# A change to a kernel

A Trainium2 kernel in raw Bass. Each change is traced through the code before it is run; then its result is given, and at the end why.

## The inputs

From the reference program:

~~~python
kernel_name = 'mk_gnn_resnorm_d1_gnn_r8_849a8b'
_drawn_inputs = setup_inputs
def setup_inputs(seed: int=0):
    np.random.seed(seed)
    _w = jnp.asarray
    def _rec_inputs():
        import jax
        import jax.numpy as jnp
        _gk = jax.random.key(seed)
        x = -0.0005121 + 1.001 * jax.random.normal(jax.random.fold_in(_gk, 1), (12500, 32), jnp.float32)
        src = jax.random.randint(jax.random.fold_in(_gk, 2), (400000,), 0, 12500, jnp.int32)
        dst = jax.random.randint(jax.random.fold_in(_gk, 3), (400000,), 0, 12500, jnp.int32)
        _o = jnp.argsort(dst, stable=True)
        src = src[_o]
        dst = dst[_o]
        edge_attr_32 = -9.77346e-05 + 0.999888 * jax.random.normal(jax.random.fold_in(_gk, 12), (400000, 32), jnp.float32)
        return (x, src, dst, edge_attr_32)
    x, src, dst, edge_attr_32 = _rec_inputs()
    def _L0_gnn_setup():
        import jax, jax.numpy as jnp
        import numpy as np
        N_NODES = 12500
        N_EDGES = 200000
        D = 32
        key = jax.random.key(seed)
        k1, k2, k3, k4, k5 = jax.random.split(key, 5)
        node_inputs = jax.random.normal(k1, (N_NODES, D), dtype=jnp.float32)
        edge_inputs = jax.random.normal(k2, (N_EDGES, D), dtype=jnp.float32)
        src = jax.random.randint(k3, (N_EDGES,), 0, N_NODES, dtype=jnp.int32)
        dst = jax.random.randint(k4, (N_EDGES,), 0, N_NODES, dtype=jnp.int32)
        lim = 1.0 / np.sqrt(D)
        W = jax.random.uniform(k5, (D, D), minval=-lim, maxval=lim, dtype=jnp.float32)
        b = jnp.zeros((D,), dtype=jnp.float32)
        eps = jnp.zeros((1,), dtype=jnp.float32)
        return {'node_inputs': node_inputs, 'edge_inputs': edge_inputs, 'src': src, 'dst': dst, 'W': W, 'b': b, 'eps': eps}
    _L0_gnn_all = _L0_gnn_setup()
    _L0_gnn_in = {k: v for k, v in _L0_gnn_all.items() if k in ('W', 'b', 'eps')}
    del _L0_gnn_all
    return {'x': x, 'src': src, 'dst': dst, 'edge_attr_32': edge_attr_32, 'L0_gnn_W': _L0_gnn_in['W'], 'L0_gnn_b': _L0_gnn_in['b'], 'L0_gnn_eps': _L0_gnn_in['eps']}
def setup_inputs(seed=0):
    import zlib
    import numpy as np
    out = dict(_drawn_inputs(seed))
    spreads = {'L0_gnn_b': (0.0, 0.708)}
    factors = {}
    for name, (base, spread) in spreads.items():
        noise = np.random.default_rng([zlib.crc32(name.encode()), seed]).standard_normal(out[name].shape)
        drawn = base * np.exp(spread * noise) if base else spread * noise
        out[name] = jnp.asarray(drawn.astype(out[name].dtype))
    for name, factor in factors.items():
        out[name] = (out[name] * factor).astype(out[name].dtype)
    return out
~~~

## The kernel

This version passes the check below. Parts that the changes do not touch are left out, as marked.

~~~python
import concourse.bass as bass
from concourse import mybir
from collections import namedtuple
from contextlib import ExitStack
Step = namedtuple("Step", "s u inside turns")
P = 128
PARTS = 3
def gnn_kernel(nc, x, src, dst, edge, weight, bias, eps, out):
    F32, I32, BF16 = mybir.dt.float32, mybir.dt.int32, mybir.dt.bfloat16
    F16, U16 = mybir.dt.float16, mybir.dt.uint16
    ALU, ACT, AX = mybir.AluOpType, mybir.ActivationFunctionType, mybir.AxisListType
    NODES, D = x.shape
    EDGES = src.shape[0]
    LOOK = 7
    POOLED = 7
    TILES = LOOK + POOLED
    SHORT = EDGES // P % TILES
    BATCH, FIRST = P * TILES, P * SHORT
    ROWS = (EDGES - FIRST) // BATCH
    BATCHES = ROWS + 1
    RING = 4
    ROW = TILES * D
    EVEN = 32
    BUCKETS = EVEN
    SUBS = NODES // (P * EVEN)
    SPLIT = SUBS * P * EVEN
    REST = NODES - SPLIT
    KEPT = -(-REST // EVEN)
    HALF = P // 2
    CAP = HALF - KEPT
    SLOTS = BUCKETS * CAP
    COLS = P * LOOK
    SIDE = P // D
    GROUPS = EVEN // 2
    KEYS = GROUPS // SIDE
    BLOCKS = (SUBS + 1) * EVEN
    FOUND = SIDE * D
# ... lines 38 to 43 stand in the diff
    PAD = NODES + WINDOW
    FOUND_PARTS = PARTS * D
    SPANS = 2
# ... lines 47 to 53 stand in the diff
    NP = 125
    NEAR = 4
    NT = NODES // (NP * NEAR)
    OGROUP = 4
    ROUNDS_OUT = [(0, NT % OGROUP)] + [(t, OGROUP) for t in range(NT % OGROUP, NT, OGROUP)]
    LN_EPS = 1e-5
    ZRING = 4
# ... lines 61 to 76 left out
    x_v = x.rearrange("(t p i) f -> p t (i f)", p=NP, i=NEAR)
# ... lines 78 to 85 left out
    with ctx:
        def sb(name, shape, dt=F32):
            return ctx.enter_context(nc.sbuf_tensor(name, shape, dt))
        def ps(name, cols=512):
            return ctx.enter_context(nc.psum_tensor(name, [P, cols], F32))
# ... lines 91 to 97 stand in the diff
        xparts = sb("xparts", [P, BLOCKS, PARTS, D], BF16)
        oh1_store = sb("oh1", [P, SUBS * EVEN * D * 2], BF16)
        oh2 = sb("oh2", [P, KEYS, COLS], BF16)
# ... lines 101 to 127 stand in the diff
        base_first = sb("base_first", [P, 1])
        base_row = sb("base_row", [1, SPANS, BATCHES], I32)
        iota = sb("iota", [P, P], F16)
        lane_blocks = sb("lane_blocks", [P, KEYS, P], F16)
# ... lines 132 to 135 left out
        before = sb("before", [P, P], F16)
        ones = sb("ones", [P, P], F16)
        ident = sb("ident", [P, P])
        ident_half = sb("ident_half", [P, P], F16)
        aggX = sb("aggX", [P, PAD])
# ... lines 141 to 146 left out
        zeros = sb("zeros", [P, 1])
# ... lines 148 to 165 left out
        found = ps("found", 2 * 512)
        ranks = ps("ranks")
        win = ps("win")
# ... lines 169 to 175 stand in the diff
        keys_i = keys[:, :, :].rearrange("p s c -> p (s c)").bitcast(I32)
        iota_i = keys_i[:, 0:P]
        lanes_i = keys_i[:, P:P + KEYS]
        lane_bits = keys_i[:, P + KEYS:P + KEYS + 2]
        xT = [found[:, 0:512], found[:, 512:1024]]
        zT = l1
# ... lines 182 to 190 stand in the diff
        index_loaded = [sem(f"index_loaded{s}") for s in range(RING)]
        edges_loaded = [sem(f"edges_loaded{s}") for s in range(RING)]
        rows_gathered = [sem(f"rows_gathered{s}") for s in range(RING)]
        gathers_started = sem("gathers_started")
        sums_ready = sem("sums_ready")
# ... lines 196 to 198 left out
        win_added = [sem(f"win_added{g}") for g in range(SPANS)]
        ob_ready = sem("ob_ready")
        ranks_ready = sem("ranks_ready")
        counts_ready = sem("counts_ready")
        rank_ready = sem("rank_ready")
# ... lines 204 to 210 stand in the diff
        key_written = sem("key_written")
        slots_loaded = [sem(f"slots_loaded{s}") for s in range(2)]
        keys_loaded = [sem(f"keys_loaded{s}") for s in range(RING)]
# ... lines 214 to 223 left out
        picked_ready = sem("picked_ready")
# ... lines 225 to 228 left out
        nodes_ready = sem("nodes_ready")
        nodes_turned = sem("nodes_turned")
        nodes_taken = [sem(f"nodes_taken{h}") for h in range(2)]
        x_high = sem("x_high")
        x_rest = sem("x_rest")
        x_mid = sem("x_mid")
        dst_loaded = sem("dst_loaded")
        dst_first_loaded = sem("dst_first_loaded")
        x_loaded = sem("x_loaded")
        zeros_ready = sem("zeros_ready")
        aggX_cleared = sem("aggX_cleared")
# ... lines 240 to 247 left out
        ones_ready = sem("ones_ready")
# ... lines 249 to 252 left out
        xT_ready = sem("xT_ready")
        x_copied = sem("x_copied")
# ... lines 255 to 286 left out
        def has(st, ahead, count):
            return st.inside or 0 <= st.s + ahead < count
        def slot_of(st, ahead, n):
            return (st.u + ahead) % n
# ... lines 291 to 296 left out
        def row_of(m):
            return (m - 1) % BATCHES if isinstance(m, int) else m - 1
        def wait_count(eng, semaphore, count):
            if not (isinstance(count, int) and count <= 0):
                eng.wait_ge(semaphore, count)
        def messages(slot, n):
            return msg[slot][:, 0:n * D].rearrange("p (j f) -> p j f", f=D)
        def spans_of(n):
            return [range(0, min(n, POOLED)), range(POOLED, n)][:1 if n <= POOLED else SPANS]
        def gathered(slot, use):
            return use * (16 * POOLED) + (16 * SHORT if slot == 0 else 16 * POOLED)
# ... lines 308 to 314 stand in the diff
            return store[:, 0:n].rearrange("p (o c) -> p o c", o=1).to_broadcast([P, tiles, n])
        def lanes_of(b, times, n):
            return lane_blocks[:, b:b + 1, 0:n].to_broadcast([P, times, n])
# ... lines 318 to 323 left out
        def turned_sources(k):
            return l1[k][:, :].rearrange("p (t b) -> p t b", t=2)
        def turned_nodes(k):
            return found[:, (k % 2) * 512:(k % 2 + 1) * 512].rearrange("p (t b) -> p t b", t=2)
# ... lines 328 to 332 left out
        def z_of(k):
            return z[k % ZRING][0:NP, 0:ROUNDS_OUT[k][1] * P]
        def sq_of(k):
# ... lines 336 to 342 stand in the diff
        def _(sp):
            for h, b0, b1 in HALF_ROWS:
                sp.dma_start(src_rows[0:b1 - b0, h, :], looked_rows[b0:b1, :]).then_inc(src_loaded[h], 16)
            sp.dma_start(index[0][:, 0:SHORT], src_first).then_inc(index_loaded[0], 16)
            for b in range(1, RING):
                sp.dma_start(index[b][:, :], src_pooled[b - 1]).then_inc(index_loaded[b], 16)
            for h, b0, b1 in HALF_ROWS:
                sp.dma_start(dst_rows[0:b1 - b0, h, :], dst_rows_v[b0:b1, :]).then_inc(dst_loaded, 16)
            sp.dma_start(dst_first_sb[:, 0:SHORT], dst_first).then_inc(dst_first_loaded, 16)
            sp.dma_start(dst_first_sb[:, SHORT:SHORT + 1], dst[0:1].rearrange("(a b) -> a b", a=1).to_broadcast([P, 1])).then_inc(dst_first_loaded, 16)
            for r in range(P // D):
                sp.dma_start(w_rep[:, r * D:(r + 1) * D], weight).then_inc(weights_loaded, 16)
            sp.dma_start(scale[:, :], eps.rearrange("(a b) -> a b", a=1).to_broadcast([P, 1])).then_inc(small_loaded, 16)
            sp.dma_start(bias_row[:, :, :], bias.rearrange("(a o f) -> a o f", a=1, o=1).to_broadcast([1, SIDE, D])).then_inc(small_loaded, 16)
            def load_index(st):
                if has(st, 4, BATCHES) and not (isinstance(st.s, int) and st.s + 4 < RING):
                    slot, use = slot_of(st, 4, RING), uses(st, 4)
# ... lines 360 to 449 left out
        def _(dve):
            own_steps = [0]
            def own(ins):
                own_steps[0] += 1
                ins.then_inc(setup_step, 1)
                dve.wait_ge(setup_step, own_steps[0])
            nc.vector.memset(kept_stage, 0.0).then_inc(stage_cleared, 1)
            nc.vector.memset(zeros[:, :], 0.0).then_inc(zeros_ready, 1)
            nc.vector.memset(ones[:, :].bitcast(U16), 0x3C00)
            nc.vector.memset(one_row[:, :], 1.0)
# ... lines 460 to 466 stand in the diff
            nc.vector.tensor_copy(win_iota, iota_i[:, 0:WINDOW])
            own(nc.vector.tensor_copy(lanes[:, :], lanes_i))
            own(nc.vector.tensor_scalar(lane_bits[:, 1:2], lanes_i[:, 0:1], D - 1, None, ALU.bitwise_and))
            own(nc.vector.tensor_copy(lane_feature[:, :], lane_bits[:, 1:2]))
            nc.vector.tensor_scalar(fold[:, :], iota_i[:, 0:D], lane_feature[:, 0:1], None, ALU.is_equal)
            nc.vector.tensor_copy(lane_blocks[:, :, :], lanes[:, :].rearrange("p (b o) -> p b o", o=1).to_broadcast([P, KEYS, P]))
            nc.vector.tensor_scalar(minus_lanes[:, :], lanes[:, :], -1.0, None, ALU.mult)
            nc.vector.tensor_scalar(kept_rows[:, :], iota_i[:, 0:HALF], lanes[:, 0:1], float(CAP), ALU.subtract, ALU.is_equal)
            nc.vector.tensor_scalar(before[:, :], iota_i, lanes[:, 0:1], None, ALU.is_gt)
            nc.vector.tensor_scalar(ident_half[:, :], iota_i, lanes[:, 0:1], None, ALU.is_equal)
# ... lines 477 to 505 stand in the diff
            describe(slice(0, EARLY))
            def split_x():
                groups = [(x_stage[:, j * EVEN:(j + 1) * EVEN, :], xparts[:, j * EVEN:(j + 1) * EVEN, :, :]) for j in range(SUBS)]
                groups.append((kept_stage, xparts[0:KEPT, SUBS * EVEN:BLOCKS, :, :]))
                for g, (stage, parts) in enumerate(groups):
                    dve.wait_ge(x_high, g + 1)
                    nc.vector.tensor_tensor(stage, stage, parts[:, :, 0, :], ALU.subtract).then_inc(x_rest, 1)
                for g, (stage, parts) in enumerate(groups):
                    dve.wait_ge(x_mid, g + 1)
                    done = nc.vector.tensor_tensor(parts[:, :, 2, :], stage, parts[:, :, 1, :], ALU.subtract)
                done.then_inc(xparts_ready, 1)
            def prepare_weights():
# ... lines 518 to 528 left out
                for i in range(NEAR):
                    at = slice(i * D, (i + 1) * D)
                    done = nc.vector.scalar_tensor_tensor(wx[at, at], wb[at, :], scale[at, 0:1], ident_c[at, :], ALU.mult, ALU.add)
                done.then_inc(wb_ready, 1)
            def place_nodes():
                dve.wait_ge(dst_loaded, 32)
                for h, b0, b1 in HALF_ROWS:
                    for g in range(SPANS):
                        last = nc.vector.tensor_copy(base_col[0:b1 - b0, h, g:g + 1], dst_rows[0:b1 - b0, h, g * P * POOLED:g * P * POOLED + 1])
                own(last)
                for h, b0, b1 in HALF_ROWS:
                    for g, n in (0, P * POOLED), (P * POOLED, P * LOOK):
                        nc.vector.tensor_scalar(rel_rows[0:b1 - b0, h, g:g + n], dst_rows[0:b1 - b0, h, g:g + n],
# ... lines 542 to 558 stand in the diff
                    r = st.s + 3
                    wait_count(dve, products_ready, r)
                    nc.vector.tensor_tensor(ob[:, :, :], count_up(rank_iota, LOOK, BUCKETS), each(of_row(bucket, r), LOOK, BUCKETS),
                                            ALU.is_equal).then_inc(ob_ready, 1)
            def count_before(st):
                if has(st, 2, ROWS):
# ... lines 565 to 597 stand in the diff
                    r, two = st.s + 1, slot_of(st, 1, 2)
# ... lines 599 to 608 stand in the diff
                    r, four = st.s, slot_of(st, 0, RING)
                    if b == 0:
                        if isinstance(r, int) and r == 0:
                            dve.wait_ge(sources_cast, 2)
                        dve.wait_ge(keys_loaded[four], uses(st, 0) * 16 + 16)
# ... lines 614 to 632 stand in the diff
                    dve.wait_ge(picked_ready, (st.s - 1) * SIDE + (k + 1))
# ... lines 634 to 653 stand in the diff
                if has(st, 0, BATCHES):
                    m = st.s
# ... lines 656 to 700 stand in the diff
                        take_sources(slice(EARLY, ROWS)).then_inc(sources_taken, 1)
# ... lines 702 to 712 stand in the diff
            dve.wait_ge(win_added[0], BATCHES)
            dve.wait_ge(win_added[1], ROWS)
            own(nc.vector.tensor_scalar(bad[:, :], bad[:, :], float(CAP), None, ALU.is_ge))
            own(nc.vector.scalar_tensor_tensor(bad[:, :], rel_max[:, :], float(WINDOW), bad[:, :], ALU.is_ge, ALU.add))
            nc.vector.scalar_tensor_tensor(bad[:, :], rel_min[:, :], 0.0, bad[:, :], ALU.is_lt, ALU.add).then_inc(bad_ready, 1)
            dve.wait_ge(bad_summed, 1)
            nc.vector.tensor_copy(far_flag[:, :], ranks[0:1, 0:1]).then_inc(flag_ready, 1)
            dve.wait_ge(flag_ready, 1)
            reach = dve.value_load(far_flag[0:1, 0:1], min_val=0, max_val=P * 3)
            with dve.If(reach >= 1):
                nc.vector.memset(aggX[0:SUMS, :], 0.0).then_inc(far_added, 1)
# ... lines 724 to 743 left out
            for k in range(len(ROUNDS_OUT) + 1):
# ... lines 745 to 748 left out
                if k >= 1:
# ... lines 750 to 754 left out
                    nc.vector.tensor_tensor(nodes_of(y_sb[:, t0:t0 + per, :].rearrange("p t c -> p (t c)")), nodes_of(z_of(k - 1)),
                                            rstd[:, t].rearrange("p (n o) -> p n o", o=1).to_broadcast([NP, per * NEAR, D]),
                                            ALU.mult).then_inc(out_ready, 1)
        @block.scalar
        def _(act):
            for j in range(SUBS):
                act.dma_start(x_stage[:, j * EVEN:(j + 1) * EVEN, :].rearrange("p b f -> p (b f)"), x_even[j]).then_inc(stage_loaded[j], 16)
            act.wait_ge(stage_cleared, 1)
# ... lines 763 to 772 stand in the diff
                        act.wait_ge(stage_loaded[j], 16)
                    else:
                        act.wait_ge(x_rest, j + 1)
                    nc.scalar.copy(xparts[:, j * EVEN:(j + 1) * EVEN, part, :], x_stage[:, j * EVEN:(j + 1) * EVEN, :]).then_inc(done, 1)
                if part == 0:
                    act.wait_ge(stage_loaded[SUBS], 32)
                else:
# ... lines 780 to 795 stand in the diff
                    act.wait_ge(l1_ready, r * KEYS + some.stop)
                    wait_count(act, blocks_looked, (r - 1) * KEYS + some.stop)
                    nc.scalar.copy(table[:, some, :], l1_all[:, :].rearrange("p (k c) -> p k c", k=KEYS)[:, some, 0:PARTS * FOUND]).then_inc(table_ready, 1)
            def copy_slots(st):
                if has(st, 2, ROWS):
                    r, two = st.s + 2, slot_of(st, 2, 2)
                    wait_count(act, slots_written, (r - 1) * 16)
                    act.wait_ge(slots_ready, r + 1)
                    nc.scalar.copy(slot_row[:, two, :], slot_ps).then_inc(slots_copied, 1)
            def relu(st):
                if has(st, 0, BATCHES):
                    m, slot = st.s, slot_of(st, 0, RING)
                    n = tiles_of(m)
                    act.wait_ge(sums_ready, m + 1)
                    wait_count(act, win_ready, m)
                    nc.scalar.activation(relus[:, 0:n, :], messages(slot, n), ACT.Relu).then_inc(relu_ready, 1)
            def square_slots(st):
                if has(st, 1, ROWS):
                    r, two = st.s + 1, slot_of(st, 1, 2)
                    act.wait_ge(slots_loaded[two], pair_uses(st, 1) * 16 + 16)
# ... lines 816 to 827 stand in the diff
                    r, four = st.s, slot_of(st, 0, RING)
                    if b == DVE_KEYS:
                        if isinstance(r, int) and r == 0:
# ... lines 831 to 833 left out
                    nc.scalar.activation(oh2[:, b, :], keys[:, four, :], ACT.Square, bias=minus_lanes[:, b:b + 1]).then_inc(keys_squared, 1)
            def mark_keys(st):
                if has(st, 0, ROWS):
                    act.wait_ge(keys_squared, (st.s + 1) * (KEYS - DVE_KEYS))
                    at = oh2[:, DVE_KEYS:KEYS, :]
                    nc.scalar.activation(at, at, ACT.Relu, scale=-2.0, bias=1.0).then_inc(oh2_act_ready, 1)
            def step(st):
                if not st.inside and st.s == 0:
                    for k in range(1, TILES // 2, 2):
                        take_nodes(nc.scalar.copy, act, k)
                for b in range(DVE_KEYS, KEYS):
# ... lines 845 to 862 stand in the diff
            reach = act.value_load(far_flag[0:1, 0:1], min_val=0, max_val=P * 3)
            with act.If(reach >= 1):
# ... lines 865 to 889 left out
        def _(pe):
            pe.wait_ge(ident_ready, 1)
            pe.wait_ge(ones_ready, 1)
            for h, b0, b1 in HALF_ROWS:
                pe.wait_ge(sources_cast, h + 1)
                for t in range(LOOK):
# ... lines 896 to 903 stand in the diff
                    for i in range(n):
                        last = nc.tensor.transpose(xT_round(k)[:, i * NP:(i + 1) * NP], x_sb[:, t0 + i, :], ident[0:NP, 0:NP])
# ... lines 906 to 912 stand in the diff
                    for t in range(2):
                        j = 2 * k + t
                        at = j if j < POOLED else j - POOLED
                        for h, b0, b1 in HALF_ROWS:
                            span = rel_rows[0:b1 - b0, h, :].rearrange("b (g p t) -> b g t p", g=SPANS, t=LOOK)[:, j // POOLED, at, :]
                            last = nc.tensor.matmul(turned_nodes(k)[:, t, b0:b1], span, ident_half[0:b1 - b0, 0:b1 - b0], start=True, stop=True)
                    last.then_inc(nodes_turned, 1)
                pe.wait_ge(wb_ready, 1)
                for g in range(SPANS):
                    for h, b0, b1 in HALF_ROWS:
                        last = nc.tensor.matmul(win[0:1, g * ROWS + b0:g * ROWS + b1], base_col[0:b1 - b0, h, g:g + 1], ident[0:b1 - b0, 0:b1 - b0], start=True, stop=True)
                last.then_inc(bases_spread, 1)
# ... lines 925 to 955 left out
            def look_in_table(st, b):
                if has(st, 0, ROWS):
                    r = st.s
                    if b == 0:
                        wait_count(pe, picked_ready, r * SIDE)
                    if b < DVE_KEYS:
                        pe.wait_ge(oh2_ready, r * DVE_KEYS + (b + 1))
                    else:
                        pe.wait_ge(oh2_act_ready, r + 1)
                    pe.wait_ge(table_ready, r * 2 + b * 2 // KEYS + 1)
                    marks = oh2[:, b, :].rearrange("p (e t) -> p t e", t=LOOK)
                    for t in range(LOOK):
                        for n in range(PARTS):
                            last = nc.tensor.matmul(
                                found[:, t * FOUND:(t + 1) * FOUND], marks[:, t, :],
                                table[:, b, n * FOUND:(n + 1) * FOUND],
                                start=(b == 0 and n == 0 and t % FOUND_BANK == 0), stop=(b == KEYS - 1 and n == PARTS - 1),
                                skip_group_check=True)
                    last.then_inc(blocks_looked, 1)
            def sum_tiles(n):
                for g, tiles in enumerate(spans_of(n)):
                    for j in tiles:
                        last = nc.tensor.matmul(win_sums(g), relus[:, j, :], onehots[:, j, :], start=(j == tiles.start), stop=(j == tiles.stop - 1))
                return last
            def sum_batch(st):
                if has(st, -1, BATCHES):
# ... lines 982 to 984 left out
                    wait_count(pe, win_added[0], m)
                    wait_count(pe, win_added[1], m - 1)
# ... lines 987 to 989 left out
            def count_ranks(st):
                if has(st, 3, ROWS):
                    r = st.s + 3
# ... lines 993 to 1000 stand in the diff
                    r = st.s + 2
                    pe.wait_ge(placed_ready, r + 1)
                    wait_count(pe, slots_copied, r)
                    for t in range(LOOK):
                        last = nc.tensor.matmul(slot_ps, placed[:, t, :], in_slot[:, t, :], start=(t == 0), stop=(t == LOOK - 1))
                    last.then_inc(slots_ready, 1)
            def step(st):
                look_in_buckets(st)
# ... lines 1009 to 1022 stand in the diff
            pe.wait_ge(bad_ready, 1)
            nc.tensor.matmul(ranks[0:1, 0:1], bad[:, :], one_col[:, :], start=True, stop=True).then_inc(bad_summed, 1)
# ... lines 1025 to 1074 left out
~~~

## The check

Each version is built for the chip and then run in the instruction-level simulator with its race detector on. The run must end, and the outputs must be finite and agree with the reference within bounds. A version can fail by a data race, a semaphore race, a deadlock, NaN or inf, wrong values, a read of memory that it has not written, or a refusal by the build. The simulator fills memory that was never written with NaN and refuses most reads of bytes that still belong to an earlier tile.

## Change 1, to the kernel above

~~~diff
--- before.py
+++ after.py
@@ -38,6 +38,7 @@
     FOUND_BANK = 512 // FOUND
     RUN = 2 * CAP
     DVE_SUBS = SUBS - 1
+    SHARED = 2 * RUN
     DVE_KEYS = KEYS - 2
     WINDOW = 40
     WINDOWS = -(-NODES // WINDOW)
@@ -47,7 +48,7 @@
     SUMS = SPANS * D
     CLEARS = 4
     TURNS = [(0, 2), (2, 4), (4, POOLED)]
-    EARLY = 8
+    EARLY, CHUNK = 8, 72
     HEAD, FROM, TO = 4, -3, ROWS + 3
     ROUNDS = (ROWS - 3 - HEAD) // RING
     TAIL = HEAD + ROUNDS * RING
@@ -91,7 +92,7 @@
         def sem(name):
             return ctx.enter_context(nc.semaphore(name))
         index = [sb(f"index{s}", [P, POOLED], I32) for s in range(RING)]
-        rows_all = sb("rows_all", [P, RING * POOLED * D])
+        rows_all = sb("rows_all", [P, RING * ROW])
         msg = [sb(f"msg{s}", [P, max(ROW, OGROUP * NP)]) for s in range(RING)]
         relus = sb("relus", [P, TILES, D])
         onehots = sb("onehots", [P, TILES, WINDOW])
@@ -101,27 +102,23 @@
         slots = sb("slots", [P, 2, SLOTS], F16)
         keys = sb("keys", [P, RING, COLS], F16)
         table = sb("table", [P, KEYS, PARTS * FOUND], BF16)
-        bucket = sb("bucket", [P, ROWS, LOOK], F16)
-        place = sb("place", [P, ROWS, LOOK], F16)
-        key_base = sb("key_base", [P, ROWS, LOOK], F16)
+        bucket = sb("bucket", [P, LOOK, ROWS], F16)
+        place = sb("place", [P, LOOK, ROWS], F16)
+        key_base = sb("key_base", [P, LOOK, ROWS], F16)
         ob = sb("ob", [P, LOOK, BUCKETS], F16)
         counts = sb("counts", [P, LOOK, BUCKETS], F16)
-        rank = sb("rank", [P, LOOK], F16)
         key = sb("key", [P, 2, LOOK], F16)
         in_slot = sb("in_slot", [P, LOOK, CAP], F16)
         placed = sb("placed", [P, LOOK, BUCKETS], F16)
         slot_row = sb("slot_row", [BUCKETS, 2, CAP], F16)
         mask = sb("mask", [P, 2, LOOK, SIDE], F16)
-        picked = sb("picked", [P, LOOK, D])
-        side = sb("side", [P, ROWS, LOOK], F16)
-        twins = sb("twins", [P, ROWS, LOOK], F16)
-        alike = sb("alike", [P, 64, LOOK], F16)
+        side = sb("side", [P, LOOK, ROWS], F16)
         lane_feature = sb("lane_feature", [P, 1])
         fold = sb("fold", [P, D])
-        rel = sb("rel", [P, BATCHES, TILES], F16)
+        rel = sb("rel", [P, TILES, BATCHES], F16)
         src_f = sb("src_f", [P, 2, COLS])
-        src_sb = sb("src_sb", [P, ROWS, LOOK], I32)
-        bits_store = sb("bits", [P, 64, LOOK], I32)
+        src_sb = sb("src_sb", [P, LOOK, ROWS], I32)
+        bits_store = sb("bits", [P, LOOK, CHUNK], I32)
         dst_rows = sb("dst_rows", [P, 2, BATCH], I32)
         dst_first_sb = sb("dst_first_sb", [P, SHORT + 1], I32)
         base_col = sb("base_col", [P, 2, SPANS])
@@ -169,7 +166,7 @@
         oh1 = oh1_store[:, 0:SUBS * SLOTS].rearrange("p (j c) -> p j c", j=SUBS)
         x_stage = oh1_store[:, :].bitcast(F32).rearrange("p (c f) -> p c f", f=D)
         kept_stage = slots[0:KEPT, :, :].rearrange("p s c -> p (s c)").bitcast(F32)[:, 0:EVEN * D].rearrange("p (b f) -> p b f", f=D)
-        x_sb = aggX[0:NP, 0:NT * P].rearrange("p (t c) -> p t c", c=P)
+        x_sb = dst_rows[0:NP, :, :].rearrange("p h c -> p (h c)").bitcast(F32)[:, 0:NT * P].rearrange("p (t c) -> p t c", c=P)
         y_sb = xparts[0:NP, :, :, :].rearrange("p b n f -> p (b n f)").bitcast(F32)[:, 0:NT * P].rearrange("p (t c) -> p t c", c=P)
         src_rows = oh2[:, :, :].rearrange("p b c -> p (b c)").bitcast(I32).rearrange("p (h c) -> p h c", h=2)
         rel_rows = src_f[:, :, :].rearrange("p h c -> p (h c)").bitcast(F16).rearrange("p (h c) -> p h c", h=2)
@@ -182,9 +179,9 @@
         z = [found[:, 0:512], found[:, 512:1024], ranks, win]
         zT_sb = msg
         sq_v = oh1_store[:, :].bitcast(F32)
-        rows = [rows_all[:, s * POOLED * D:(s + 1) * POOLED * D] for s in range(RING)]
+        rows = [rows_all[:, s * ROW:(s + 1) * ROW] for s in range(RING)]
         far_rows = rows_all[:, 0:ROW]
-        rank_ps = ranks[:, 0:BUCKETS]
+        rank_ps = ranks[:, 0:LOOK * BUCKETS].rearrange("p (t b) -> p t b", b=BUCKETS)
         slot_ps = ranks[0:BUCKETS, 384:384 + CAP]
         rank_iota = ranks[:, 448:448 + CAP]
         win_iota = win[:, 512 - WINDOW:512]
@@ -204,7 +201,6 @@
         key_ready = sem("key_ready")
         products_ready = sem("products_ready")
         placed_ready = sem("placed_ready")
-        place_ready = sem("place_ready")
         slots_ready = sem("slots_ready")
         slots_copied = sem("slots_copied")
         slots_written = sem("slots_written")
@@ -308,7 +304,7 @@
         def edges_in(slot, use):
             return use * (16 * SPANS) + (16 if slot == 0 else 16 * SPANS)
         def of_row(store, row):
-            return store[:, bass.ds(row, 1), :].rearrange("p o t -> p (o t)")
+            return store[:, :, bass.ds(row, 1)].rearrange("p t o -> p (t o)")
         def each(values, tiles, n):
             return values.rearrange("p (t o) -> p t o", o=1).to_broadcast([P, tiles, n])
         def count_up(store, tiles, n):
@@ -336,7 +332,7 @@
             return sq_v[0:NP, (k % ZRING) * 512:(k % ZRING) * 512 + ROUNDS_OUT[k][1] * P]
         def take_nodes(copy, eng, k):
             eng.wait_ge(nodes_turned, k + 1)
-            copy(rel[:, 0:ROWS, 2 * k:2 * k + 2].rearrange("p b t -> p t b"), turned_nodes(k)[:, :, 0:ROWS]).then_inc(nodes_taken[k % 2], 1)
+            copy(rel[:, 2 * k:2 * k + 2, 0:ROWS], turned_nodes(k)[:, :, 0:ROWS]).then_inc(nodes_taken[k % 2], 1)
         def one(ap3, b):
             return ap3[bass.ds(b, 1), :, :].rearrange("o p f -> (o p) f")
         @block.sync
@@ -460,7 +456,7 @@
             nc.vector.memset(one_col[:, :], 1.0)
             nc.vector.memset(lneps[:, :], LN_EPS)
             nc.vector.memset(wx[:, :], 0.0)
-            nc.vector.memset(rel[:, ROWS, :].bitcast(U16), 0).then_inc(ones_ready, 1)
+            nc.vector.memset(rel[:, :, ROWS].bitcast(U16), 0).then_inc(ones_ready, 1)
             dve.wait_ge(iota_ready, 2)
             nc.vector.tensor_copy(iota[:, :], iota_i)
             nc.vector.tensor_copy(rank_iota, iota_i[:, 0:CAP])
@@ -477,29 +473,23 @@
             nc.vector.tensor_scalar(ident[:, :], iota_i, lanes[:, 0:1], None, ALU.is_equal).then_inc(ident_ready, 1)
             dve.wait_ge(ident_ready, 1)
             def describe(some):
-                n, count = src_sb[:, some, :], some.stop - some.start
-                t = bits_store[:, 0:count, :]
+                n, count = src_sb[:, :, some], some.stop - some.start
+                t = bits_store[:, :, 0:count]
                 own(nc.vector.tensor_scalar(t, n, EVEN - 1, None, ALU.bitwise_and))
-                own(nc.vector.tensor_scalar(bucket[:, some, :], n, float(SPLIT), float(EVEN), ALU.is_ge, ALU.mult))
-                own(nc.vector.tensor_tensor(bucket[:, some, :], bucket[:, some, :], t, ALU.max))
+                own(nc.vector.tensor_scalar(bucket[:, :, some], n, float(SPLIT), float(EVEN), ALU.is_ge, ALU.mult))
+                own(nc.vector.tensor_tensor(bucket[:, :, some], bucket[:, :, some], t, ALU.max))
                 own(nc.vector.tensor_scalar(t, n, EVEN.bit_length() - 1, None, ALU.logical_shift_right))
-                nc.vector.tensor_copy(place[:, some, :], t)
-                own(nc.vector.scalar_tensor_tensor(key_base[:, some, :], t, float(SUBS * P), t, ALU.is_ge, ALU.mult))
-                own(nc.vector.tensor_scalar(key_base[:, some, :], key_base[:, some, :], float(CAP - SUBS * P), 0.0, ALU.add, ALU.max))
+                nc.vector.tensor_copy(place[:, :, some], t)
+                own(nc.vector.scalar_tensor_tensor(key_base[:, :, some], t, float(SUBS * P), t, ALU.is_ge, ALU.mult))
+                own(nc.vector.tensor_scalar(key_base[:, :, some], key_base[:, :, some], float(CAP - SUBS * P), 0.0, ALU.add, ALU.max))
                 own(nc.vector.tensor_scalar(t, n, EVEN - SIDE, 4, ALU.bitwise_and, ALU.logical_shift_left))
-                own(nc.vector.tensor_tensor(key_base[:, some, :], key_base[:, some, :], t, ALU.add))
+                own(nc.vector.tensor_tensor(key_base[:, :, some], key_base[:, :, some], t, ALU.add))
                 own(nc.vector.tensor_scalar(t, n, SIDE - 1, None, ALU.bitwise_and))
-                own(nc.vector.tensor_copy(side[:, some, :], t))
-                own(nc.vector.memset(twins[:, some, :].bitcast(U16), 0))
-                for d in range(1, LOOK):
-                    own(nc.vector.tensor_tensor(alike[:, 0:count, d:], bucket[:, some, d:], bucket[:, some, 0:LOOK - d], ALU.is_equal))
-                    own(nc.vector.tensor_tensor(twins[:, some, d:], twins[:, some, d:], alike[:, 0:count, d:], ALU.add))
-                own(nc.vector.scalar_tensor_tensor(twins[:, some, :], bucket[:, some, :], float(BUCKETS), twins[:, some, :], ALU.is_lt, ALU.mult))
-                own(nc.vector.tensor_tensor(key_base[:, some, :], key_base[:, some, :], twins[:, some, :], ALU.add))
+                own(nc.vector.tensor_copy(side[:, :, some], t))
             def take_sources(some):
                 for k in range((LOOK + 1) // 2):
                     tiles = slice(2 * k, min(2 * k + 2, LOOK))
-                    last = nc.vector.tensor_copy(src_sb[:, some, tiles].rearrange("p b t -> p t b"), turned_sources(k)[:, 0:tiles.stop - tiles.start, some])
+                    last = nc.vector.tensor_copy(src_sb[:, tiles, some], turned_sources(k)[:, 0:tiles.stop - tiles.start, some])
                 return last
             dve.wait_ge(sources_turned, 2)
             own(take_sources(slice(0, EARLY)))
@@ -542,17 +532,20 @@
                                                 base_col[0:b1 - b0, h, (g > 0):(g > 0) + 1], None, ALU.subtract).then_inc(nodes_ready, 1)
                 dve.wait_ge(dst_first_loaded, 32)
                 own(nc.vector.tensor_copy(base_first[:, :], dst_first_sb[:, SHORT:SHORT + 1]))
-                nc.vector.tensor_scalar(rel[:, ROWS, 0:SHORT], dst_first_sb[:, 0:SHORT], base_first[:, 0:1], None, ALU.subtract)
+                nc.vector.tensor_scalar(rel[:, 0:SHORT, ROWS], dst_first_sb[:, 0:SHORT], base_first[:, 0:1], None, ALU.subtract)
+            def take_all_nodes():
                 for k in range(0, TILES // 2, 2):
                     take_nodes(nc.vector.tensor_copy, dve, k)
                 dve.wait_ge(bases_spread, 1)
                 for g in range(SPANS):
                     nc.vector.tensor_copy(base_row[:, g, 0:ROWS], win[0:1, g * ROWS:(g + 1) * ROWS])
                 own(nc.vector.tensor_copy(base_row[:, 0, ROWS:BATCHES], dst_first_sb[0:1, SHORT:SHORT + 1]))
+            def describe_chunk(k):
+                describe(slice(EARLY + k * CHUNK, min(EARLY + (k + 1) * CHUNK, ROWS)))
             def find_far():
                 nc.vector.tensor_reduce(rel_max[:, :], rel[:, :, :], AX.XY, ALU.max)
                 nc.vector.tensor_reduce(rel_min[:, :], rel[:, :, :], AX.XY, ALU.min)
-                dve.wait_ge(place_ready, ROWS)
+                dve.wait_ge(rank_ready, ROWS)
                 own(nc.vector.tensor_reduce(bad[:, :], bucket[:, :, :], AX.XY, ALU.max))
             def mark_buckets(st):
                 if has(st, 3, ROWS):
@@ -565,33 +558,27 @@
                     r = st.s + 2
                     dve.wait_ge(ob_ready, r + 1)
                     dve.wait_ge(ranks_ready, r + 1)
-                    nc.vector.tensor_tensor(counts[:, :, :], ob[:, :, :], rank_ps.rearrange("p (o b) -> p o b", o=1).to_broadcast([P, LOOK, BUCKETS]),
-                                            ALU.mult).then_inc(counts_ready, 1)
+                    nc.vector.tensor_tensor(counts[:, :, :], ob[:, :, :], rank_ps, ALU.mult).then_inc(counts_ready, 1)
             def find_rank(st):
                 if has(st, 2, ROWS):
                     r = st.s + 2
-                    dve.wait_ge(counts_ready, r + 1)
                     with nc.allow_low_precision(reason="whole numbers up to 1024"):
-                        nc.vector.tensor_reduce(rank[:, :], counts[:, :, :], AX.X, ALU.add).then_inc(rank_ready, 1)
-            def count_twins(st):
-                if has(st, 2, ROWS):
-                    r = st.s + 2
-                    dve.wait_ge(rank_ready, r + 1)
-                    nc.vector.tensor_tensor(of_row(bucket, r), rank[:, :], of_row(twins, r), ALU.add).then_inc(place_ready, 1)
+                        nc.vector.tensor_reduce(of_row(bucket, r), counts[:, :, :], AX.X, ALU.add).then_inc(rank_ready, 1)
             def place_sources(st):
                 if has(st, 2, ROWS):
                     r = st.s + 2
                     wait_count(dve, slots_ready, r)
+                    dve.wait_ge(counts_ready, r + 1)
                     nc.vector.tensor_tensor(placed[:, :, :], ob[:, :, :], each(of_row(place, r), LOOK, BUCKETS), ALU.mult).then_inc(products_ready, 1)
             def give_key(st):
                 if has(st, 2, ROWS):
                     r = st.s + 2
                     wait_count(dve, key_written, (r - 1) * 16)
-                    nc.vector.tensor_tensor(key[:, slot_of(st, 2, 2), :], rank[:, :], of_row(key_base, r), ALU.add).then_inc(key_ready, 1)
+                    dve.wait_ge(rank_ready, r + 1)
+                    nc.vector.tensor_tensor(key[:, slot_of(st, 2, 2), :], of_row(bucket, r), of_row(key_base, r), ALU.add).then_inc(key_ready, 1)
             def give_slots(st):
                 if has(st, 2, ROWS):
                     r = st.s + 2
-                    dve.wait_ge(place_ready, r + 1)
                     nc.vector.tensor_tensor(in_slot[:, :, :], count_up(rank_iota, LOOK, CAP), each(of_row(bucket, r), LOOK, CAP), ALU.is_equal).then_inc(placed_ready, 1)
             def mark_slots(st, j, h):
                 if has(st, 1, ROWS):
@@ -599,10 +586,13 @@
                     if j == 0 and h == 0:
                         dve.wait_ge(slots_loaded[two], pair_uses(st, 1) * 16 + 16)
                         wait_count(dve, l1_ready, r * KEYS)
-                    at = slice(h * SLOTS // 2, (h + 1) * SLOTS // 2)
+                    if j == DVE_SUBS:
+                        at = slice(0, SHARED)
+                    else:
+                        at = slice(h * SLOTS // 2, (h + 1) * SLOTS // 2)
                     done = nc.vector.tensor_tensor(oh1[:, j, at].rearrange("p (b c) -> p b c", c=RUN), slots[:, two, at].rearrange("p (b c) -> p b c", c=RUN),
-                                                   lanes_of(j, SLOTS // RUN // 2, RUN), ALU.is_equal)
-                    if j == DVE_SUBS - 1 and h == 1:
+                                                   lanes_of(j, (at.stop - at.start) // RUN, RUN), ALU.is_equal)
+                    if j == DVE_SUBS:
                         done.then_inc(oh1_ready, 1)
             def mark_keys(st, b):
                 if has(st, 0, ROWS):
@@ -614,19 +604,18 @@
                     wait_count(dve, blocks_looked, (r - 1) * KEYS + (b + 1))
                     nc.vector.tensor_tensor(oh2[:, b, :].rearrange("p (o c) -> p o c", c=P), keys[:, four, :].rearrange("p (o c) -> p o c", c=P),
                                             lanes_of(b, LOOK, P), ALU.is_equal).then_inc(oh2_ready, 1)
-            def wait_looked(st):
+            def mark_sides(st):
                 if has(st, -1, ROWS):
                     dve.wait_ge(sums_ready, st.s)
                     dve.wait_ge(mask_ready, st.s)
                     dve.wait_ge(blocks_looked, st.s * KEYS)
-            def mark_sides(st):
                 if has(st, 0, ROWS):
                     nc.vector.tensor_tensor(mask[:, slot_of(st, 0, 2), :, :], count_up(iota, LOOK, SIDE), each(of_row(side, st.s), LOOK, SIDE),
                                             ALU.is_equal).then_inc(mask_ready, 1)
             def pick(st, k):
                 if has(st, -1, ROWS):
-                    two = slot_of(st, -1, 2)
-                    nc.vector.copy_predicated(picked[:, :, :], mask[:, two, :, k:k + 1].bitcast(U16).to_broadcast([P, LOOK, D]),
+                    two, slot = slot_of(st, -1, 2), slot_of(st, 0, RING)
+                    nc.vector.copy_predicated(rows[slot][:, POOLED * D:ROW].rearrange("p (t f) -> p t f", f=D), mask[:, two, :, k:k + 1].bitcast(U16).to_broadcast([P, LOOK, D]),
                                               found[:, 0:LOOK * FOUND].rearrange("p (t s f) -> p t s f", t=LOOK, s=SIDE)[:, :, k, :]).then_inc(picked_ready, 1)
             def after_pick(st, k):
                 if has(st, -1, ROWS):
@@ -634,20 +623,11 @@
             def add_rows(st):
                 if has(st, 0, BATCHES):
                     m, slot, use = st.s, slot_of(st, 0, RING), uses(st, 0)
-                    first = isinstance(m, int) and m == 0
+                    got = slice(0, (SHORT if isinstance(m, int) and m == 0 else TILES) * D)
+                    after_pick(st, SIDE - 1)
                     dve.wait_ge(rows_gathered[slot], gathered(slot, use))
                     dve.wait_ge(edges_loaded[slot], edges_in(slot, use))
-                    wait_looked(st)
-                    got = slice(0, (SHORT if first else POOLED) * D)
-                    done = nc.vector.tensor_tensor(msg[slot][:, got], rows[slot][:, got], msg[slot][:, got], ALU.add)
-                    if first:
-                        done.then_inc(sums_ready, 1)
-            def add_looked(st):
-                if has(st, -1, ROWS):
-                    slot = slot_of(st, 0, RING)
-                    looked = slice(POOLED * D, ROW)
-                    after_pick(st, SIDE - 1)
-                    nc.vector.tensor_tensor(msg[slot][:, looked], picked[:, :, :].rearrange("p t f -> p (t f)"), msg[slot][:, looked], ALU.add).then_inc(sums_ready, 1)
+                    nc.vector.tensor_tensor(msg[slot][:, got], rows[slot][:, got], msg[slot][:, got], ALU.add).then_inc(sums_ready, 1)
             def mark(which, n):
                 return nc.vector.tensor_tensor(onehots[:, 0:n, :], count_up(win_iota, n, WINDOW), each(which, n, WINDOW), ALU.is_equal)
             def mark_batch(st):
@@ -656,45 +636,44 @@
                     n = tiles_of(m)
                     wait_count(dve, win_ready, m)
                     mark(of_row(rel, row_of(m))[:, 0:n], n).then_inc(onehot_ready, 1)
-            def add_window(st, g):
-                if has(st, -2, BATCHES):
+            def window_base(st, g):
+                if has(st, -2, BATCHES) and not (isinstance(st.s, int) and st.s - 2 < g):
+                    return dve.value_load(base_row[0:1, g, bass.ds(row_of(st.s - 2), 1)], min_val=0, max_val=NODES - 1)
+            def add_window(st, g, base):
+                if has(st, -2, BATCHES) and not (isinstance(st.s, int) and st.s - 2 < g):
                     m = st.s - 2
-                    count = m - g
-                    if isinstance(m, int) and m < g:
-                        return
-                    base = dve.value_load(base_row[0:1, g, bass.ds(row_of(m), 1)], min_val=0, max_val=NODES - 1)
                     if g == 0:
                         dve.wait_ge(win_ready, m + 1)
                         if isinstance(m, int) and m == 0:
                             dve.wait_ge(aggX_cleared, CLEARS)
-                    wait_count(dve, win_added[g], count)
+                    wait_count(dve, win_added[g], m - g)
                     at = aggX[g * D:(g + 1) * D, bass.ds(base, WINDOW)]
                     nc.vector.tensor_tensor(at, at, win_sums(g), ALU.add).then_inc(win_added[g], 1)
             def step(st):
-                add_window(st, 0)
-                add_window(st, 1)
+                first, second = window_base(st, 0), window_base(st, 1)
                 for b in range(DVE_KEYS):
                     mark_keys(st, b)
-                add_rows(st)
+                mark_sides(st)
                 pick(st, 0)
                 after_pick(st, 0)
-                mark_sides(st)
+                add_window(st, 0, first)
                 pick(st, 1)
                 after_pick(st, 1)
-                count_before(st)
+                add_window(st, 1, second)
                 pick(st, 2)
                 after_pick(st, 2)
+                count_before(st)
+                pick(st, 3)
+                place_sources(st)
                 find_rank(st)
-                pick(st, 3)
-                add_looked(st)
-                count_twins(st)
-                place_sources(st)
+                add_rows(st)
                 give_key(st)
                 mark_buckets(st)
                 give_slots(st)
                 for j in range(DVE_SUBS):
                     for h in range(2):
                         mark_slots(st, j, h)
+                mark_slots(st, DVE_SUBS, 0)
                 mark_batch(st)
                 if not st.inside:
                     if st.s == FROM + 1:
@@ -702,11 +681,12 @@
                         dve.wait_ge(sources_taken, 1)
                         split_x()
                         prepare_weights()
+                        place_nodes()
+                        describe_chunk(0)
                     if st.s == FROM + 2:
-                        place_nodes()
-                    if 0 <= st.s < HEAD:
-                        count = -(-(ROWS - EARLY) // HEAD)
-                        describe(slice(EARLY + st.s * count, min(EARLY + (st.s + 1) * count, ROWS)))
+                        take_all_nodes()
+                    if 0 <= st.s < 2:
+                        describe_chunk(st.s + 1)
                     if st.s == ROWS:
                         find_far()
             steps(dve, step)
@@ -763,10 +743,16 @@
             act.dma_start(kept_stage[0:KEPT - 1, :, :].rearrange("p b f -> p (b f)"),
                           x[SPLIT:NODES - REST % EVEN, :].rearrange("(p b) f -> p (b f)", b=EVEN)).then_inc(stage_loaded[SUBS], 16)
             act.dma_start(kept_stage[KEPT - 1:KEPT, 0:REST % EVEN, :], x[NODES - REST % EVEN:NODES, :].rearrange("(o b) f -> o b f", o=1)).then_inc(stage_loaded[SUBS], 16)
-            act.dma_start(x_sb, x_v).then_inc(x_loaded, 16)
+            def clear_sums(k):
+                if k == 0:
+                    act.wait_ge(zeros_ready, 1)
+                n = PAD // CLEARS
+                nc.scalar.copy(aggX[0:SUMS, k * n:(k + 1) * n], zeros[0:SUMS, :].to_broadcast([SUMS, n])).then_inc(aggX_cleared, 1)
             for h, b0, b1 in HALF_ROWS:
                 act.wait_ge(src_loaded[h], 16)
                 nc.scalar.copy(src_f[0:b1 - b0, h, :], src_rows[0:b1 - b0, h, :]).then_inc(sources_cast, 1)
+                if h == 0:
+                    clear_sums(0)
             def round_x(part, done):
                 for j in range(SUBS):
                     if part == 0:
@@ -780,16 +766,11 @@
                     act.wait_ge(x_rest, SUBS + 1)
                 nc.scalar.copy(xparts[0:KEPT, SUBS * EVEN:BLOCKS, part, :], kept_stage).then_inc(done, 1)
             round_x(0, x_high)
+            clear_sums(1)
             def turn_x():
                 for k, (t0, n) in enumerate(ROUNDS_OUT):
                     act.wait_ge(xT_ready, k + 1)
                     nc.scalar.copy(x_turned[:, t0:t0 + n, :].rearrange("c t p -> c (t p)"), xT_round(k)).then_inc(x_copied, 1)
-            def clear_sums(k):
-                if k == 0:
-                    act.wait_ge(zeros_ready, 1)
-                    act.wait_ge(xT_ready, len(ROUNDS_OUT))
-                n = PAD // CLEARS
-                nc.scalar.copy(aggX[0:SUMS, k * n:(k + 1) * n], zeros[0:SUMS, :].to_broadcast([SUMS, n])).then_inc(aggX_cleared, 1)
             def fill_table(st, h):
                 if has(st, 0, ROWS):
                     r, some = st.s, slice(h * KEYS // 2, (h + 1) * KEYS // 2)
@@ -816,12 +797,12 @@
                     wait_count(act, l1_ready, r * KEYS)
                     if isinstance(r, int) and r == 0:
                         act.wait_ge(xparts_ready, 1)
-                    nc.scalar.activation(oh1[:, DVE_SUBS, :], slots[:, two, :], ACT.Square,
+                    nc.scalar.activation(oh1[:, DVE_SUBS, SHARED:], slots[:, two, SHARED:], ACT.Square,
                                          bias=minus_lanes[:, DVE_SUBS:DVE_SUBS + 1]).then_inc(slots_squared, 1)
             def mark_slots(st):
                 if has(st, 1, ROWS):
                     act.wait_ge(slots_squared, st.s + 2)
-                    at = oh1[:, DVE_SUBS, :]
+                    at = oh1[:, DVE_SUBS, SHARED:]
                     nc.scalar.activation(at, at, ACT.Relu, scale=-2.0, bias=1.0).then_inc(oh1_act_ready, 1)
             def square_keys(st, b):
                 if has(st, 0, ROWS):
@@ -845,18 +826,19 @@
                     square_keys(st, b)
                 for h in range(2):
                     fill_table(st, h)
+                if not st.inside and st.s == 1:
+                    turn_x()
                 mark_keys(st)
                 relu(st)
+                square_slots(st)
                 copy_slots(st)
-                square_slots(st)
                 mark_slots(st)
-                if not st.inside:
-                    if st.s == FROM + 1:
-                        round_x(1, x_mid)
-                        turn_x()
-                    if FROM + 2 <= st.s < FROM + 2 + CLEARS // 2:
-                        clear_sums((st.s - FROM - 2) * 2)
-                        clear_sums((st.s - FROM - 2) * 2 + 1)
+                if not st.inside and st.s == FROM + 1:
+                    round_x(1, x_mid)
+                    act.wait_ge(nodes_ready, 2 * SPANS)
+                    act.dma_start(x_sb, x_v).then_inc(x_loaded, 16)
+                    clear_sums(2)
+                    clear_sums(3)
             steps(act, step)
             nc.scalar.activation(rstd[:, 0:1], lneps[:, :], ACT.Sqrt)
             act.wait_ge(flag_ready, 1)
@@ -896,8 +878,9 @@
                     last = nc.tensor.transpose(turned_sources(t // 2)[:, t % 2, b0:b1], src_f[0:b1 - b0, h, :].rearrange("b (p t) -> b t p", t=LOOK)[:, t, :],
                                                ident[0:b1 - b0, 0:b1 - b0])
                 last.then_inc(sources_turned, 1)
-            def turn_x():
+            def turn_x(st):
                 pe.wait_ge(x_loaded, 16)
+                pe.wait_ge(picked_ready, st.s * SIDE)
                 for k, (t0, n) in enumerate(ROUNDS_OUT):
                     if k >= 2:
                         pe.wait_ge(x_copied, k - 1)
@@ -906,7 +889,6 @@
                     last.then_inc(xT_ready, 1)
             def turn_nodes():
                 pe.wait_ge(nodes_ready, 2 * SPANS)
-                pe.wait_ge(x_copied, len(ROUNDS_OUT))
                 for k in range(TILES // 2):
                     if k >= 2:
                         pe.wait_ge(nodes_taken[k % 2], k // 2)
@@ -993,8 +975,9 @@
                     pe.wait_ge(ob_ready, r + 1)
                     wait_count(pe, counts_ready, r)
                     wait_count(pe, slots_copied, r)
-                    for t in range(LOOK):
-                        last = nc.tensor.matmul(rank_ps, before[:, :], ob[:, t, :], start=(t == 0), stop=(t == LOOK - 1))
+                    nc.tensor.matmul(rank_ps, before[:, :], ob[:, :, :], start=True, stop=False)
+                    for d in range(1, LOOK):
+                        last = nc.tensor.matmul(rank_ps[:, d:LOOK, :], ones[:, :], ob[:, 0:LOOK - d, :], start=False, stop=(d == LOOK - 1))
                     last.then_inc(ranks_ready, 1)
             def fill_slots(st):
                 if has(st, 2, ROWS):
@@ -1009,14 +992,15 @@
                 if not st.inside and st.s == 0:
                     turn_nodes()
                 sum_batch(st)
+                if not st.inside and st.s == 1:
+                    turn_x(st)
                 look_in_table(st, 0)
+                look_in_table(st, 1)
                 fill_slots(st)
-                look_in_table(st, 1)
+                look_in_table(st, 2)
                 count_ranks(st)
-                look_in_table(st, 2)
                 look_in_table(st, 3)
                 if not st.inside and st.s == FROM + 1:
-                    turn_x()
                     prepare_weights()
                     place_kept()
             steps(pe, step, 1)
~~~

### Trace

1. Hunks in order.
 - Constants: `SHARED = 2 * RUN` = 228 and `CHUNK = 72`.
 - `rows_all` widens to `RING * ROW`.
 - `bucket`, `place`, `key_base`, `side`, `rel`, `src_sb` and `bits_store` become tile-major. `rank`, `picked`, `twins` and `alike` go.
 - `x_sb` moves from `aggX` to `dst_rows`. `rank_ps` widens to 224 columns of the `ranks` bank.
 - `place_ready` goes. `of_row`, `take_nodes` and `describe` follow the new layout.
 - DVE: `take_all_nodes` and `describe_chunk` are split out; ranks land in `bucket`; `mark_slots` takes columns 0:228 of the last sub-block; `pick` writes `rows[slot]`; `add_rows` does all 14 tiles; `step` is reordered.
 - ACT: `clear_sums` moves early, the x load moves to step -2, `turn_x` to step 1.
 - PE: `turn_x` moves from step -2 to step 1, `turn_nodes` loses its `x_copied` wait, and `count_ranks` accumulates over tile offsets.

2. Constants: SHORT = 3, ROWS = 223, BATCHES = 224, SUBS = 3, CAP = 57, SLOTS = 1824, KEYS = 4, SIDE = 4, FOUND = 128, FROM = -3, HEAD = 4. `ROUNDS_OUT` has 7 entries: (0,1), then six of 4. Chunks cover rows 8..80, 80..152 and 152..223, so every row is described. `mark_buckets` at step s reads row s+3, and chunk 1 runs at step 0, chunk 2 at step 1, far ahead of rows 80 and 152. Space: `rows_all` adds 3584 bytes and `bits_store` 224, while `picked` and `alike` give back 896 each and `twins` 3122. The total shrinks.

3. Is the rank still right without twins? `before` gives the count in earlier lanes of the same tile. `ones` with `rank_ps[:, d:LOOK, :]` and `ob[:, 0:LOOK - d, :]` adds all lanes of tile t-d, for d = 1..6. Each source thus gets a distinct rank within its bucket. For a kept source bucket is 32, `ob` is 0 and the rank is 0, so its key is `key_base` alone, 57..63 within its group. The values hold.

4. PSUM flags in `ranks`: the first rank matmul has `start=True` and covers all 224 columns; the rest accumulate. The Trainium skill's page on PSUM says such a first matmul clears bits over the whole bank in the written quadrants. `fill_slots` opens and closes its group on PE before `count_ranks` begins, so no open sum is lost. `rank_iota`, at columns 448..504, is data and stays.

5. Collisions in `ranks`: `count_ranks(r)` waits `ob_ready` r+1, `counts_ready` r and `slots_copied` r. The last implies `slots_ready` r, hence `placed_ready` r, so `give_slots(r-1)` has finished reading `rank_iota`. `fill_slots(r)` waits `placed_ready` r+1, which follows `mark_buckets(r+1)` on DVE. Both are ordered.

6. DVE hazards: `find_rank` lost its own wait, but `place_sources` just ahead has `dve.wait_ge(counts_ready, r + 1)`. `give_key` waits `rank_ready` r+1 before reading `of_row(bucket, r)`, and `give_slots` follows that wait. `mark_buckets` waits `products_ready`, so `ob` is free. `find_far` waits `rank_ready` ROWS.

7. `of_row` merges "t o" with t stepping 223 and o of size 1. Whether the builder merges a size-one dim this way is not printed. The resulting AP is 7 elements at one step, which is legal.

8. `pick` writes `rows[slot][:, 224:448]`; `add_rows` calls `after_pick(st, SIDE - 1)` before reading 448 columns. Each edge's side is 0..3, so four picks write every element. For batch 0 only 3*32 columns are read. No NaN gets through.

9. `x_sb` in `dst_rows`: 3200 words of 3584 fit. ACT waits `nodes_ready` 4 (two halves times two spans) before the DMA; the `base_col` copies precede those subtractions behind `own(last)`. Later reads use `dst_first_sb`, a separate buffer. `aggX` is now free, so the early `clear_sums(0)` needs only `zeros_ready`, which it waits for.

10. Does step -2 deadlock? ACT's `round_x(1, x_mid)` feeds `split_x`, DVE then runs `prepare_weights` and `place_nodes`, and ACT's wait on `nodes_ready` follows. Part of `prepare_weights` is left out; nothing printed there needs ACT past `round_x`.

11. The bank behind `turn_nodes`: `turned_nodes(k)` lies in `found` bank k % 2. It runs at PE step 0, before `look_in_table(0, 0)` overwrites `found`. Who closes the last reads? DVE reads k = 0, 2, 4, 6 in `take_all_nodes` at step -1, before `mark_keys` of step 0, whose `oh2_ready` 1 PE waits for. ACT reads k = 1, 3, 5 at the start of step 0, before `fill_table(0)`, and PE waits `table_ready` 1. Both are closed.

12. The same question for `turn_x`, now at step 1. `xT = [found[:, 0:512], found[:, 512:1024]]`; PE's printed lines transpose into `xT_round(k)` and wait `x_copied` k-1 for k >= 2, an alternation over two banks (the body of `xT_round` is left out). On entry `pe.wait_ge(picked_ready, st.s * SIDE)` = 4 means row 0's picks have read `found`. That side is closed.

13. On exit, rounds 5 and 6 are the last. Entering k = 6 PE has waited `x_copied` 5, so rounds 0..4 are copied. After transposing round 6 there is no further wait in `turn_x`. The next call is `look_in_table(st, 0)` with r = 1, whose waits are `picked_ready` 4, `oh2_ready` 1*2+1 = 3 and `table_ready` 1*2+0+1 = 3. Does any imply `x_copied` 7?
 - `picked_ready` 4 was already met on entry.
 - `oh2_ready` 3 comes from DVE `mark_keys(st, 0)` of step 1, ahead of that step's picks, so it is already met.
 - `table_ready` 3 comes from ACT `fill_table(st, 0)` of step 1, which ACT issues before `turn_x()`: "for h in range(2): fill_table(st, h)", then "if not st.inside and st.s == 1: turn_x()". It too is met without the copies.

14. So PE starts `nc.tensor.matmul(found[:, t * FOUND:(t + 1) * FOUND], ...)` for t = 0..3 into bank 0 and t = 4..6 into bank 1, while ACT may still be in `nc.scalar.copy(x_turned..., xT_round(k))` for round 6 (bank 0) or round 5 (bank 1). The copy of round 6 can begin only once `xT_ready` is 7, exactly when PE is free to go on. PE waits on ACT next only at b = 1 or 2: `table_ready` 4 at b = 2 is also met early, and `oh2_act_ready` 2 comes at b = 2, after b = 0 has overwritten both banks. Nothing orders the ACT read before the PE write. The skill's PSUM page adds that a TensorE write and a ScalarE read of one bank and quadrant collide.

15. Could the old code's line close it? The removed `pe.wait_ge(x_copied, len(ROUNDS_OUT))` stood in `turn_nodes`, which now runs at step 0, before `turn_x`. No printed wait replaced it.

16. Remaining: ACT's `oh1[:, DVE_SUBS, SHARED:]` and DVE's 0:228 are disjoint and together cover 1824. `oh1_ready` still rises once a row. `add_window` keeps its `win_ready` wait at g = 0 ahead of g = 1.

17. Weighing: the arithmetic and layout close, and no printed cycle blocks step 1. The unordered pair on `found` after `turn_x` exists on every schedule, since no semaphore chain joins the last copies to the first lookup matmuls. The forecast is a data race between ACT's copies of the last x rounds and PE's lookup of row 1.

Verdict before the run: it fails with a data race (chance of passing: 6 in 100).

### Result

The version failed with a data race.

~~~text
PsumBankConflict: PSUM bank conflict (core 0): Activation READ(found) and the earlier PE WRITE(found) both use PSUM bank 5, partitions 0-31, and nothing orders them: the earlier instruction is PE instruction #448 and engine Activation is only synchronized with PE instructions through #429.
Prior Instruction I-3215 :  PE Matmult out=[dt.float32@found_set+512:[[1024, 128], [1, 128]]] in=[dt.bfloat16@table_set+256:[[1536, 128], [1, 128]], dt.bfloat16@oh2_set+4:[[3584, 128], [7, 128]]] start_tensor_calc=False stop_tensor_calc=False tile_size=(128, 128) tile_position=(0, 0) 
Current Instruction I-2300 : ACT TensorCopy wait:S[xT_ready]>=6 out=[dt.float32@x_turned_set+2125:[[3125, 128], [1, 500]]] in=[dt.float32@found_set+512:[[1024, 128], [1, 500]]]  update:S[x_copied]++1
~~~

## Trying a fix

Steps 13 and 14 found this fault. The waiting `xT_ready>=6` copy is round 5 (`x_turned` offset 17 * 125 = 2125); the PE write at `found+512` is row 1's lookup at b = 0, t = 4, n = 2. `turn_x` must wait for all seven copies.

~~~diff
--- before.py
+++ after.py
@@ -888,4 +888,5 @@
                         last = nc.tensor.transpose(xT_round(k)[:, i * NP:(i + 1) * NP], x_sb[:, t0 + i, :], ident[0:NP, 0:NP])
                     last.then_inc(xT_ready, 1)
+                pe.wait_ge(x_copied, len(ROUNDS_OUT))
             def turn_nodes():
                 pe.wait_ge(nodes_ready, 2 * SPANS)
~~~

PE now begins row 1's lookup only after `x_copied` is 7, so both `found` banks have been read. ACT's last two copies need only `xT_ready` 6 and 7, which PE has already issued, so the wait adds no cycle. No space or count changes. The remaining risk is a fault in later steps or in the rolled loop that the first stop hid; the printed waits there appear closed. Chance of passing: 85 in 100.

The patched version passed the check.

The run ended, so PE's added wait is met, and so are the waits that ACT passes before its last copies. The check found no other fault behind the first; the patched version was not run on a chip. The patch cures the fault. It gives up only the overlap of PE's work after `turn_x` with ACT's last copies, and the first lookup group needs that order. Calling ACT's `turn_x()` before `fill_table` at step 1 would also make `table_ready` 3 follow the copies; that was not run.

## Why change 1 failed

A wait inside a loop that alternates between two banks covers a round only when a later round reuses its bank. The last two rounds must be ordered before the next user of those banks in another way: by a wait of their own, or by a chain of waits such as step 11 shows for `turn_nodes`.

The passing kernel ran `turn_x` at `FROM + 1`, and `turn_nodes` afterwards held `pe.wait_ge(x_copied, len(ROUNDS_OUT))`. The change removed that wait and moved `turn_x` past `turn_nodes`.

A chip could be harmed too (not run): the Trainium skill's PSUM page reports an error and wrong reads for a TensorE write meeting a ScalarE read in one bank and quadrant, and a late copy takes lookup sums as x.

The trace in hindsight. The forecast was right. Steps 13 and 14 decided it, and step 15 named the wait that was lost. Round 6 in the other bank was unordered as well; the message does not name that pair, and the patched version orders both.

Step 14 passes over one wait on ACT: `fill_slots`, which stands between b = 1 and b = 2, waits with r = 3 for `slots_copied` 3. ACT issues that increment in step 0, before `turn_x()`, and `count_ranks` of step 0 has already waited for it, so the finding stands. The `count_ranks` after b = 2, with r = 4, waits for `slots_copied` 4, too late for b = 0.

Step 10 rested partly on left-out lines; the patched version ran to the end. Step 12 rests on the left-out body of `xT_round`; the message bears it out for round 5, whose copy reads `found` from column 512. Step 7's doubt is settled: the version built. Its 7 elements at a step of 223 leave out `rel`, for which `of_row` gives 14 elements at a step of 224.

To carry over. When a PE phase that alternates between two PSUM banks is moved in front of another user of those banks, check that this user is ordered after the last two evacuations, since the loop's own wait covers only earlier rounds.
